# A change to a kernel

A Trainium2 kernel in raw Bass. Each change is traced through the code before it is run; then its result is given, and at the end why.

## The kernel

This version passes the check below. Lines that stand in the diff are not repeated here, as marked.

~~~python
import concourse.bass as bass
from concourse import mybir
from contextlib import ExitStack
TABLES = 26
F = TABLES + 1
D = 128
BATCH = 2048
N1, N2 = 512, 256
S, J = 4, 64
BLOCK = S * J
BLOCKS = BATCH // BLOCK
HALVES = BLOCK // 128
GM = S * F
GW = F - 1
# ... lines 15 to 25 stand in the diff
    for g, n in GROUPS:
        out.append(at)
        at += n * (g + n - 1)
    return out, at
GROUP_AT, ZUSED = group_columns()
ZC = 3
ZW = ZC * 128
A_UNITS = [[("onehot", n) for n in range(NO // 2)],
           [("rows", p) for p in range(6)] + [("bottom", 0)] + [("rows", p) for p in range(6, NR)]]
NA = [len(units) for units in A_UNITS]
C_UNITS = [("columns", q) for q in range(9)] + [("chunk", c) for c in range(ZC)] + \
          [("layer1", 0), ("layer1", 1), ("layer2", 0), ("layer3", 0)]
NC = len(C_UNITS) // 2
NHI = ZC + 4
GSETS = 8
STEPS = [("onehot", 0), ("C", 0), ("C", 1), ("rows", 0), ("C", 2), ("C", 3), ("onehot", (1, 0, 4)), ("C", 4), ("C", 5),
         ("onehot", (1, 4, 8)), ("C", 6), ("C", 7), ("rows", 1), ("C", 8), ("onehot", 2), ("C", 9), ("rows", 2), ("C", 10),
         ("onehot", 3), ("C", 11), ("rows", 3), ("C", 12), ("rows", 4), ("C", 13), ("rows", 5), ("onehot", 4),
         ("bottom", 0), ("onehot", (5, 0, 2)), ("rows", 6), ("C", 14), ("rows", 7), ("onehot", (5, 2, 5)), ("rows", 8),
         ("onehot", (5, 5, 8)), ("rows", 9), ("C", 15)] + [("B", k) for k in range(GSETS)]
FIRST_STEPS = [("onehot", 0), ("rows", 0), ("onehot", 1), ("rows", 1), ("onehot", 2), ("rows", 2), ("onehot", 3),
               ("rows", 3), ("onehot", 4), ("rows", 4), ("onehot", 5), ("rows", 5), ("bottom", 0)] + \
# ... lines 48 to 56 stand in the diff
    ACT = mybir.ActivationFunctionType
    ctx = ExitStack()
    with ctx:
        def sb(name, shape, dt=fp32):
            return ctx.enter_context(nc.sbuf_tensor(name, shape, dt))
        def pb(name, shape):
            return ctx.enter_context(nc.psum_tensor(name, shape, fp32))
        def sem(name):
            return ctx.enter_context(nc.semaphore(name))
# ... lines 66 to 74 stand in the diff
        ident = sb("ident", [128, 128])
        XT = sb("XT", [128, J, S, F])
        bottom_hi = sb("bottom_hi", [128, BLOCK], fp32r)
        bottom_lo = sb("bottom_lo", [128, BLOCK], fp32r)
        gram = sb("gram", [GM, J, GW])
# ... lines 80 to 90 stand in the diff
        w2_lo = sb("w2_lo", [128, N1 // 128, N2], fp32r)
# ... lines 92 to 97 stand in the diff
        idx_ready = [sem(f"idx_ready{i}") for i in range(2)]
# ... lines 99 to 106 stand in the diff
        raw_split = sem("raw_split")
        consts_ready = sem("consts_ready")
        vocab_ready = sem("vocab_ready")
        weights_ready = sem("weights_ready")
        pads_set = sem("pads_set")
        a_full = [sem(f"a_full{i}") for i in range(2)]
        a_done = [sem(f"a_done{i}") for i in range(2)]
        g_full = sem("g_full")
        g_part = [sem(f"g_part_{e}") for e in ("vector", "scalar")]
        g_done = [sem(f"g_done{e}") for e in ("vector", "scalar")]
        c_full = [sem(f"c_full{i}") for i in range(2)]
        c_hi_made = sem("c_hi_made")
        h1_split = sem("h1_split")
        c_done = [sem(f"c_done{i}") for i in range(2)]
        out_done = sem("out_done")
        XT_by_feature = XT[:, :, :, :].rearrange("p j s f -> p f s j")
        def xt_views(kind, n):
            if kind == "bottom":
                return XT_by_feature[:, 0:1, :, :], psA[1][:, 0:BLOCK].rearrange("p (f s j) -> p f s j", s=S, j=J)
            a, b = ROWS[n] if kind == "rows" else ONEHOT[2 * n:2 * n + 2]
            src = psA[kind == "rows"][:, 0:2 * BLOCK].rearrange("p (f s j) -> p f s j", s=S, j=J)
            return XT_by_feature[:, a + 1:b + 2:b - a, :, :], src
        def a_count(bank, unit, m):
            return m * NA[bank] + (A_UNITS[bank].index(unit) + 1)
        def as_register(engine, count):
            return count if isinstance(count, int) else engine.to_reg(count)
# ... lines 133 to 145 stand in the diff
            def load_idx(m, at, parity):
                sp.dma_start(idx[parity][:, :, :], ids[bass.ds(at, BLOCK), :].rearrange(
                    "(h p) f -> p h f", p=128)).then_inc(idx_ready[parity], 16)
            def load_bottom(at):
                sp.dma_start(bottom_rows[:, :, :], bottom[bass.ds(at, BLOCK), :].rearrange(
                    "(h p) d -> p h d", p=128)).then_inc(bottom_ready, 16)
            def load_ids(i, at):
                sp.dma_start(ids_bc[:, i, :], ids_by_table[BY_ONEHOT[i]:BY_ONEHOT[i] + 1, bass.ds(at, BLOCK)]
                             .partition_broadcast(128)).then_inc(ids_ready[i], 16)
# ... lines 155 to 162 stand in the diff
                    src = w1_pieces[n - NO - 3] if n > NO + 2 else w2.rearrange("(t p) n -> p t n", p=128)
                    sp.dma_start(raw[:, n % RAW, :].rearrange("p (t n) -> p t n", t=src.shape[1]),
                                 src).then_inc(raw_ready[n % RAW], 32)
            load_idx(0, 0, 0)
            load_piece(0)
            sp.dma_start(vocab_sb[0:VP, :], vocab).then_inc(vocab_ready, 16)
            load_ids(0, 0)
            load_ids(1, 0)
            load_piece(1)
            sp.dma_start(ident[:, :], identity).then_inc(consts_ready, 16)
            load_piece(2)
            for i in range(2, NO + 2):
                load_ids(i, 0)
            load_idx(1, BLOCK, 1)
# ... lines 177 to 209 stand in the diff
                pool.wait_ge(idx_ready[parity], (visit + 1) * 16)
                for p, pair in enumerate(ROWS):
                    if p == EXTRA and not reuse:
                        continue
                    if reuse:
                        count = as_register(pool, a_count(1, ("rows", p), m - 1))
# ... lines 216 to 221 stand in the diff
                                bass.IndirectOffsetOnAxis(ap=idx[parity][:, h, t:t + 1], axis=0),
                            ).then_inc(rows_ready[p], 16)
            gather_block(0, 0, 0, reuse=False)
            gather_block(1, 1, 0)
            with pool.Fori(1, BLOCKS // 2) as i:
                gather_block(i * 2, 0, i)
# ... lines 228 to 233 stand in the diff
                        pe.wait_ge(a_done[0], a_count(0, ("onehot", t // 2), m) - 1)
# ... lines 235 to 246 stand in the diff
                pe.wait_ge(a_done[1], a_count(1, ("bottom", 0), m) - 1)
                if first:
                    pe.wait_ge(consts_ready, 16)
                pe.wait_ge(bottom_ready, (m + 1) * 16)
                for h in range(HALVES):
                    last = nc.tensor.transpose(psA[1][:, h * 128:(h + 1) * 128], bottom_rows[:, h, :], ident[:, :])
                last.then_inc(a_full[1], 1)
            def extra_tables(m):
                pe.wait_ge(a_done[1], a_count(1, ("rows", EXTRA), m) - 1)
# ... lines 256 to 277 stand in the diff
                    for i in range(2):
                        pe.wait_ge(a_done[i], (m + 1) * NA[i])
                if not first or k >= 2:
                    for e in range(2):
                        pe.wait_ge(g_done[e], m * GSETS + k - 1)
                for i in range(8):
                    last = nc.tensor.matmul(psG[k % 2][0:GM, i // 4, (i % 4) * S * GW:(i % 4 + 1) * S * GW],
                                            XT[:, 8 * k + i, :, :].rearrange("p s f -> p (s f)"), XT[:, 8 * k + i, :, 1:F],
                                            start=True, stop=True)
                last.then_inc(g_full, 1)
            def layer(out_rows, w_hi, w_lo, n, features, chunks, ends):
                columns = slice(n * 128, (n + 1) * 128)
                products = [p for t in chunks for hi, lo in [features[t]]
                            for p in ((w_hi[:, t, columns], hi), (w_hi[:, t, columns], lo), (w_lo[:, t, columns], hi))]
                for q, (w, x) in enumerate(products):
                    last = nc.tensor.matmul(out_rows, w, x, start=(ends[0] and q == 0),
                                            stop=(ends[1] and q == len(products) - 1))
                return last
            def phase_c(u, m, first):
                kind, n = C_UNITS[u]
                bank = psC[u % 2]
                bank_free = as_register(pe, m * NC + u // 2)
                if kind == "columns":
                    grams_there = as_register(pe, (m + 1) * GSETS)
                    pe.wait_ge(consts_ready, 16)
                    if n == 0:
                        for i in range(2):
                            pe.wait_ge(g_done[i], grams_there)
                elif kind == "chunk":
                    columns_there = [as_register(pe, m * NC + 5 - i) for i in range(2)]
                    pe.wait_ge(pads_set, 1)
                    if n == 0:
                        for i in range(2):
                            pe.wait_ge(c_done[i], columns_there[i])
                if not first or u >= 2:
                    pe.wait_ge(c_done[u % 2], bank_free)
                if kind == "columns":
                    g0, count = GROUPS[n]
                    for i in range(count):
                        last = nc.tensor.transpose(bank[0:J, i * GM:(i + 1) * GM], gram[:, :, g0 - 1 + i],
                                                   ident[0:GM, 0:GM])
                elif kind == "chunk":
                    for s in range(S):
                        last = nc.tensor.transpose(bank[:, s * J:(s + 1) * J], pairs[:, s, n * 128:(n + 1) * 128],
                                                   ident[0:J, 0:J])
                elif kind == "layer1":
# ... lines 324 to 330 stand in the diff
                    chunk_order = (ZC, 0, 1, 2)
                    for i in range(2):
                        for t in chunk_order:
                            if n == 0 and i == 0 and t < ZC:
                                unit = C_UNITS.index(("chunk", t))
                                pe.wait_ge(c_done[unit % 2], m * NC + (unit // 2 + 1))
                            last = layer(bank[:, i * BLOCK:(i + 1) * BLOCK], w1_hi, w1_lo, 2 * n + i, features,
                                         [t], (t == chunk_order[0], t == chunk_order[-1]))
                elif kind == "layer2":
                    features = [(h1_hi[:, t, :], h1_lo[:, t, :]) for t in range(N1 // 128)]
                    for i in range(2):
                        for t in range(N1 // 128):
                            if i == 0 and t % 2 == 0:
                                pe.wait_ge(h1_split, m * 2 + (t // 2 + 1))
                            elif i == 0:
                                pe.wait_ge(c_done[t // 2], m * NC + 7)
                            last = layer(bank[:, i * BLOCK:(i + 1) * BLOCK], w2_hi, w2_lo, i, features,
                                         [t], (t == 0, t == N1 // 128 - 1))
                else:
                    pe.wait_ge(c_done[0], m * NC + 8)
                    for t in range(N2 // 128):
# ... lines 352 to 358 stand in the diff
                    elif step == "onehot":
                        if isinstance(n, tuple):
                            onehot_table(n[0], m, first, range(n[1], n[2]))
# ... lines 362 to 378 stand in the diff
            rows_to = F * (s + 1)
            src = psG[k % 2][0:rows_to, b, 0:4 * S * GW].rearrange("p (j s g) -> p j s g", s=S, g=GW)[:, :, s, :]
            return gram[0:rows_to, 8 * k + 4 * b:8 * k + 4 * b + 4, :], src
        def parts(k, s, m):
            return (m * GSETS + k) * (S - 1) + (S - s)
        def pair_views(n):
            g0, count = GROUPS[n]
            width = g0 + count - 1
            src = psC[n % 2][0:J, 0:count * GM].rearrange("p (g s f) -> p g s f", s=S, f=F)[:, :, :, 0:width]
            dst = pairs[:, :, GROUP_AT[n]:GROUP_AT[n] + count * width].rearrange("p s (g f) -> p g s f", g=count)
            return dst, src
# ... lines 390 to 406 stand in the diff
                if VK - 1 in slices:
                    last.then_inc(onehot_made[t], 1)
            def split_piece(n):
                hi, lo, lanes = PIECES[n]
                dve.wait_ge(hi_made, n + 1)
                nc.vector.tensor_tensor(lo, raw[0:lanes, n % RAW, :], hi.bitcast(fp32),
                                        ALU.subtract).then_inc(raw_split, 1)
            def phase_a(n, m):
                dve.wait_ge(a_full[0], a_count(0, ("onehot", n), m))
                dst, src = xt_views("onehot", n)
                nc.vector.tensor_copy(dst, src).then_inc(a_done[0], 1)
            def bottom_output(m):
                dve.wait_ge(a_done[1], a_count(1, ("bottom", 0), m))
                nc.vector.tensor_tensor(bottom_lo[:, :].rearrange("p (s j) -> p s j", s=S),
                                        XT[:, :, :, 0].rearrange("p j s -> p s j"),
                                        bottom_hi[:, :].bitcast(fp32).rearrange("p (s j) -> p s j", s=S),
                                        ALU.subtract).then_inc(bottom_split, 1)
            def phase_b(k, m):
                dve.wait_ge(g_full, m * GSETS + k + 1)
                for s in reversed(range(S)):
                    dst, src = gram_views(k, 0, s)
                    if s < S - 1:
                        dve.wait_ge(g_part[0], parts(k, s + 1, m))
                    nc.vector.tensor_copy(dst, src).then_inc(g_part[0] if s else g_done[0], 1)
            def phase_c(u, m):
                kind, n = C_UNITS[u]
                if kind == "chunk":
                    dve.wait_ge(c_hi_made, m * NHI + n + 1)
                    nc.vector.tensor_tensor(pairs_lo[:, n, :], psC[u % 2][:, 0:BLOCK],
                                            pairs_hi[:, n, :].bitcast(fp32), ALU.subtract).then_inc(c_done[u % 2], 1)
                elif kind == "layer1":
                    for i in range(2):
                        dve.wait_ge(c_hi_made, m * NHI + (ZC + 2 * n + i + 1))
                        nc.vector.tensor_tensor(h1_lo[:, 2 * n + i, :], h1[:, i, :], h1_hi[:, 2 * n + i, :].bitcast(fp32),
                                                ALU.subtract).then_inc(c_done[u % 2] if i else h1_split, 1)
                elif u % 2 == 0:
                    dve.wait_ge(c_full[0], m * NC + u // 2 + 1)
                    if kind == "columns":
                        dst, src = pair_views(n)
                        last = nc.vector.tensor_copy(dst, src)
                    else:
                        for i in range(2):
                            last = nc.vector.tensor_scalar(h2[:, i, :], psC[0][:, i * BLOCK:(i + 1) * BLOCK],
                                                           b2_sb[:, i:i + 1], 0.0, ALU.add, ALU.max)
                    last.then_inc(c_done[0], 1)
            def first_block():
                dve.wait_ge(vocab_ready, 16)
                for t in range(NO + 2):
                    split_piece(t)
                    make_onehot(t, 0, first=True)
                    if t in (2, 4):
                        phase_a((t - 2) // 2, 0)
                    if t == NO:
                        bottom_output(0)
# ... lines 461 to 480 stand in the diff
                    elif step == "bottom":
                        bottom_output(m)
                    elif step == "B":
                        phase_b(n, m)
# ... lines 485 to 494 stand in the diff
        def _(act):
            def split_piece(n):
                hi, lo, lanes = PIECES[n]
                act.wait_ge(raw_ready[n % RAW], (n // RAW + 1) * 32)
                nc.scalar.copy(hi, raw[0:lanes, n % RAW, :]).then_inc(hi_made, 1)
            def phase_a(kind, n, m):
                act.wait_ge(a_full[1], a_count(1, (kind, n), m))
                if kind == "bottom":
                    nc.scalar.copy(bottom_hi[:, :], psA[1][:, 0:BLOCK])
                dst, src = xt_views(kind, n)
                nc.scalar.copy(dst, src).then_inc(a_done[1], 1)
            def phase_b(k, m):
                act.wait_ge(g_full, m * GSETS + k + 1)
                for s in reversed(range(S)):
                    dst, src = gram_views(k, 1, s)
# ... lines 510 to 516 stand in the diff
                    nc.scalar.copy(pairs_hi[:, n, :], psC[u % 2][:, 0:BLOCK]).then_inc(c_hi_made, 1)
                elif kind == "layer1":
                    act.wait_ge(c_full[u % 2], m * NC + u // 2 + 1)
                    if n == 1:
                        act.wait_ge(c_done[0], m * NC + 7)
                    for i in range(2):
                        for h in (h1[:, i, :], h1_hi[:, 2 * n + i, :]):
                            last = nc.scalar.activation(h, psC[u % 2][:, i * BLOCK:(i + 1) * BLOCK],
                                                        ACT.Relu, bias=b1_sb[:, 2 * n + i:2 * n + i + 1])
                        last.then_inc(c_hi_made, 1)
                elif u % 2 == 1:
                    act.wait_ge(c_full[1], m * NC + u // 2 + 1)
                    if kind == "columns":
# ... lines 530 to 560 stand in the diff
        width = g0 + count - 1
        for i in range(count):
            for f in range(g0 + i):
                rows[at + i * width + f] = f * F - f * (f + 1) // 2 + (g0 + i - f - 1)
    pairs = F * (F - 1) // 2
    return rows + list(range(pairs, pairs + D))
def kernel(**inputs):
    import numpy as np
    import concourse.bacc as bacc
    from concourse.bass_utils import run_bass_kernel_spmd as run
    nc = bacc.Bacc("TRN2", target_bir_lowering=False, num_devices=1)
    src = np.array(w1_rows())
    w1 = np.zeros((ZW + D, N1), inputs["W_top1"].dtype)
    w1[src >= 0] = np.asarray(inputs["W_top1"])[src[src >= 0]]
    arrays = {
        "bottom": inputs["r_bottom_output"],
        "ids": inputs["ids"],
        "ids_by_table": np.asarray(inputs["ids"]).T,
        **{f"tbl_{t}": inputs[f"tbl_{t}"] for t in range(TABLES)},
        "w1": w1,
        "b1": np.asarray(inputs["b_top1"]).reshape(N1 // 128, 128).T,
        "w2": inputs["W_top2"],
        "b2": np.asarray(inputs["b_top2"]).reshape(N2 // 128, 128).T,
        "w3": np.asarray(inputs["W_top3"]).reshape(N2 // 128, 128).T,
        "identity": np.eye(128, dtype=np.float32),
        "vocab": np.arange(VP * VK, dtype=np.float32).reshape(VP, VK),
    }
    arrays = {f"in_{k}": np.ascontiguousarray(a) for k, a in arrays.items()}
    aps = {k[3:]: nc.dram_tensor(k, a.shape, mybir.dt.from_np(a.dtype), kind="ExternalInput").ap()
           for k, a in arrays.items()}
    out = nc.dram_tensor("out_y", (BATCH, 1), mybir.dt.float32, kind="ExternalOutput").ap()
    dlrm_tower(nc, aps["bottom"], aps["ids"], aps["ids_by_table"], [aps[f"tbl_{t}"] for t in range(TABLES)],
               aps["w1"], aps["b1"], aps["w2"], aps["b2"], aps["w3"], aps["identity"], aps["vocab"], out)
    return run(nc, [arrays], core_ids=[0]).results[0]["out_y"]
~~~

## The check

Each version is built for the chip and then run in the instruction-level simulator with its race detector on. The run must end, and the outputs must be finite and agree with the reference within bounds. A version can fail by a data race, a semaphore race, a deadlock, NaN or inf, wrong values, a read of memory that it has not written, or a refusal by the build. The simulator fills memory that was never written with NaN and refuses most reads of bytes that still belong to an earlier tile.

## Change 1, to the kernel above

~~~diff
--- before.py
+++ after.py
@@ -15,11 +15,13 @@
 ONEHOT = [6, 7, 8, 9, 10, 12]
 RAW = 3
 VP, VK = 125, 8
-BUFFER = [0, 1, 2, 3, 0, 1, 2, 3]
+BUFFER = [0, 1, 2, 3, 0, 1, 2, 3, 2]
 ROWS = [(0, 1), (2, 3), (4, 5), (11, 13), (14, 15), (17, 18), (16, 21), (19, 20), (22, 23), (24, 25)]
 NO, NR = len(ONEHOT), len(ROWS)
 EXTRA = 6
-BY_ONEHOT = ONEHOT + list(ROWS[EXTRA])
+SHARED = 8
+SHARED_TABLE = NO + 2
+BY_ONEHOT = ONEHOT + list(ROWS[EXTRA]) + [ROWS[SHARED][0]]
 GROUPS = [(g, 3) for g in range(1, 25, 3)] + [(25, 2)]
 def group_columns():
     at, out = 0, []
@@ -48,9 +50,10 @@
               [("rows", p) for p in range(EXTRA, NR)] + [("B", k) for k in range(GSETS)]
 LAST_OF_UNIT = [(1, 4, 8), 3, (5, 5, 8)]
 ALL = range(VK)
-MAKE = {("C", 12): [(4, 0, ALL)], ("C", 13): [(5, 0, ALL)], ("bottom", 0): [(2, 1, ALL)], ("rows", 6): [(3, 1, ALL)],
-        ("C", 15): [(0, 1, ALL)], **{("B", k): [(1, 1, [k])] for k in range(GSETS)}}
-MADE_AHEAD = 4
+MAKE = {**{("C", k): [(2, 0, [k])] for k in range(VK)}, ("C", 12): [(4, 0, ALL)], ("C", 13): [(5, 0, ALL)],
+        ("bottom", 0): [(SHARED_TABLE, 0, ALL)], ("rows", 6): [(3, 1, ALL)], ("C", 15): [(0, 1, ALL)],
+        **{("B", k): [(1, 1, [k])] for k in range(GSETS)}}
+MADE_AHEAD = (3, 0, 1)
 def dlrm_tower(nc, bottom, ids, ids_by_table, tables, w1, b1, w2, b2, w3, identity, vocab, out):
     fp32, fp32r, i32 = mybir.dt.float32, mybir.dt.float32r, mybir.dt.int32
     ALU = mybir.AluOpType
@@ -66,9 +69,8 @@
         idx = [sb(f"idx{i}", [128, HALVES, TABLES], i32) for i in range(2)]
         rows = sb("rows", [128, NR, 2, HALVES, D])
         bottom_rows = sb("bottom_rows", [128, HALVES, D])
-        ids_bc = sb("ids_bc", [128, NO + 2, BLOCK], i32)
+        ids_bc = sb("ids_bc", [128, len(BY_ONEHOT), BLOCK], i32)
         onehot = sb("onehot", [128, max(BUFFER) + 1, VK, BLOCK], fp32r)
-        raw = sb("raw", [128, RAW, VK * D])
         table_hi = sb("table_hi", [128, NO, VK * D], fp32r)
         table_lo = sb("table_lo", [128, NO, VK * D], fp32r)
         vocab_sb = sb("vocab_sb", [128, VK])
@@ -80,11 +82,11 @@
         pairs = sb("pairs", [J, S, ZW])
         pairs_hi = sb("pairs_hi", [128, ZC, BLOCK], fp32r)
         pairs_lo = sb("pairs_lo", [128, ZC, BLOCK], fp32r)
-        h1 = sb("h1", [128, 2, BLOCK])
         h1_hi = sb("h1_hi", [128, N1 // 128, BLOCK], fp32r)
         h1_lo = sb("h1_lo", [128, N1 // 128, BLOCK], fp32r)
         h2 = sb("h2", [128, N2 // 128, BLOCK])
-        y = raw[0:1, 0:BATCH // (VK * D), :].rearrange("p a b -> p (a b)")
+        h1 = h2
+        y = sb("y", [1, 2, BLOCK])
         w1_hi = sb("w1_hi", [128, N1 // 128, N1], fp32r)
         w1_lo = sb("w1_lo", [128, N1 // 128, N1], fp32r)
         w2_hi = sb("w2_hi", [128, N1 // 128, N2], fp32r)
@@ -92,6 +94,9 @@
         w3_sb = sb("w3_sb", [128, N2 // 128])
         b1_sb = sb("b1_sb", [128, N1 // 128])
         b2_sb = sb("b2_sb", [128, N2 // 128])
+        with nc.sbuf_tensor("raw", [128, RAW, VK * D], fp32) as raw:
+            pass
+        shared = sb("shared", [128, 2, VK * D], fp32r)
         psA = [pb(f"psA{i}", [128, 512]) for i in range(2)]
         psG = [pb(f"psG{i}", [128, 2, 512]) for i in range(2)]
         psC = [pb(f"psC{i}", [128, 512]) for i in range(2)]
@@ -99,8 +104,8 @@
         rows_ready = [sem(f"rows_ready{p}") for p in range(NR)]
         bottom_ready = sem("bottom_ready")
         bottom_split = sem("bottom_split")
-        ids_ready = [sem(f"ids_ready{i}") for i in range(NO + 2)]
-        onehot_made = [sem(f"onehot_made{t}") for t in range(NO + 2)]
+        ids_ready = [sem(f"ids_ready{i}") for i in range(len(BY_ONEHOT))]
+        onehot_made = [sem(f"onehot_made{t}") for t in range(len(BY_ONEHOT))]
         onehot_used = [sem(f"onehot_used{t}") for t in range(NO)]
         raw_ready = [sem(f"raw_ready{i}") for i in range(RAW)]
         hi_made = sem("hi_made")
@@ -133,13 +138,17 @@
         def table_parts(t):
             if t < NO:
                 return table_hi[0:VP, t, :], table_lo[0:VP, t, :]
+            if t == SHARED_TABLE:
+                return [shared[0:VP, i, :] for i in (0, 1)]
             at = 2 * (t - NO)
             return [w[0:VP, at:at + 2, :].rearrange("p t n -> p (t n)") for w in (w1_hi, w1_lo)]
         def two_d(w):
             return w.rearrange("p t n -> p (t n)")
         w1_pieces = w1.rearrange("(i t p) n -> i p t n", i=2, p=128)
         PIECES = [(*table_parts(t), VP) for t in range(NO + 2)] + [(two_d(w2_hi[:, :, :]), two_d(w2_lo[:, :, :]), 128)] + \
-                 [(two_d(w1_hi[:, i:i + 2, :]), two_d(w1_lo[:, i:i + 2, :]), 128) for i in (0, 2)]
+                 [(two_d(w1_hi[:, i:i + 2, :]), two_d(w1_lo[:, i:i + 2, :]), 128) for i in (0, 2)] + \
+                 [(*table_parts(SHARED_TABLE), VP)]
+        assert (len(PIECES) - 1) % RAW == RAW - 1
         block = ctx.enter_context(nc.Block())
         @block.sync
         def _(sp):
@@ -155,8 +164,8 @@
             def load_piece(n):
                 if n >= RAW:
                     sp.wait_ge(raw_split, n - RAW + 1)
-                if n < NO + 2:
-                    src = tables[BY_ONEHOT[n]].rearrange("(p k) d -> p (k d)", k=VK)
+                if n < NO + 2 or n == len(PIECES) - 1:
+                    src = tables[BY_ONEHOT[min(n, SHARED_TABLE)]].rearrange("(p k) d -> p (k d)", k=VK)
                     sp.dma_start(raw[0:112, n % RAW, :], src[0:112, :]).then_inc(raw_ready[n % RAW], 16)
                     sp.dma_start(raw[112:VP, n % RAW, :], src[112:VP, :]).then_inc(raw_ready[n % RAW], 16)
                 else:
@@ -177,33 +186,45 @@
             load_bottom(0)
             for n in range(RAW, NO + 2):
                 load_piece(n)
-            for i in range(MADE_AHEAD):
+            for i in (2,) + MADE_AHEAD:
                 sp.wait_ge(onehot_made[i], 1)
                 load_ids(i, BLOCK)
+            load_ids(SHARED_TABLE, BLOCK)
             for n in range(NO + 2, len(PIECES)):
                 load_piece(n)
             sp.dma_start(w3_sb[:, :], w3).then_inc(weights_ready, 16)
             sp.dma_start(b1_sb[:, :], b1).then_inc(weights_ready, 16)
             sp.dma_start(b2_sb[:, :], b2).then_inc(weights_ready, 16)
-            def refill(m, parity, more=2):
-                for i in range(MADE_AHEAD, NO):
-                    sp.wait_ge(onehot_made[i], m + 1)
-                    load_ids(i, (m + 1) * BLOCK)
+            def store_y(m, parity):
+                sp.wait_ge(c_done[1], (m + 1) * NC)
+                sp.dma_start(out[bass.ds(m * BLOCK, BLOCK), :].rearrange("b o -> o b"),
+                             y[:, parity, :]).then_inc(out_done, 16)
+            def refill(m, i, odd, running=True, more=2):
+                for t in (2, 4, 5)[not running:]:
+                    sp.wait_ge(onehot_made[t], m + 1)
+                    load_ids(t, (m + 1) * BLOCK)
                 sp.wait_ge(a_full[1], a_count(1, ("bottom", 0), m))
                 load_bottom((m + 1) * BLOCK)
+                if odd:
+                    sp.wait_ge(onehot_made[SHARED_TABLE], i + 1)
+                    load_ids(SHARED_TABLE, (m + 2) * BLOCK)
                 if more >= 2:
-                    for i in (2, 3, 0, 1):
-                        sp.wait_ge(onehot_made[i], m + 2)
-                        load_ids(i, (m + 2) * BLOCK)
+                    for t in MADE_AHEAD:
+                        sp.wait_ge(onehot_made[t], m + 2)
+                        load_ids(t, (m + 2) * BLOCK)
                     sp.wait_ge(rows_ready[NR - 1], (m + 1) * 64)
-                    load_idx(m + 2, (m + 2) * BLOCK, parity)
-            with sp.Fori(0, BLOCKS // 2 - 1) as i:
-                refill(i * 2, 0)
-                refill(i * 2 + 1, 1)
-            refill(BLOCKS - 2, 0, 1)
-            sp.wait_ge(c_done[1], BLOCKS * NC)
-            sp.dma_start(out.rearrange("b o -> o b"), y[:, :]).then_inc(out_done, 16)
-            sp.wait_ge(out_done, 16)
+                    load_idx(m + 2, (m + 2) * BLOCK, odd)
+                if running:
+                    store_y(m - 1, 1 - odd)
+            refill(0, 0, 0, running=False)
+            refill(1, 0, 1)
+            with sp.Fori(1, BLOCKS // 2 - 1) as i:
+                refill(i * 2, i, 0)
+                refill(i * 2 + 1, i, 1)
+            refill(BLOCKS - 2, BLOCKS // 2 - 1, 0, more=1)
+            store_y(BLOCKS - 2, 0)
+            store_y(BLOCKS - 1, 1)
+            sp.wait_ge(out_done, BLOCKS * 16)
         @block.gpsimd
         def _(pool):
             def gather_block(m, parity, visit, reuse=True):
@@ -216,6 +237,8 @@
                         pool.wait_ge(idx_ready[parity], 16)
                         pool.wait_ge(a_full[1], count)
                     for n, t in enumerate(pair):
+                        if (p, n) == (SHARED, 0) and parity == 1:
+                            continue
                         for h in range(HALVES):
                             nc.gpsimd.indirect_dma_start(
                                 rows[:, p, n, h, :], None, tables[t],
@@ -228,6 +251,12 @@
                 gather_block(i * 2 + 1, 1, i)
         @block.tensor
         def _(pe):
+            def onehot_products(features, t, slices):
+                for k in slices:
+                    for q, part in enumerate(table_parts(t)):
+                        last = nc.tensor.matmul(features, part[:, k * D:(k + 1) * D], onehot[0:VP, BUFFER[t], k, :],
+                                                start=(k == 0 and q == 0), stop=(k == VK - 1 and q == 1))
+                return last
             def onehot_table(t, m, first, slices=ALL):
                 if 0 in slices:
                     if t % 2 == 0 and not (first and t == 0):
@@ -235,12 +264,7 @@
                     if first:
                         pe.wait_ge(raw_split, t + 1)
                     pe.wait_ge(onehot_made[t], m + 1)
-                for k in slices:
-                    for part in (table_hi, table_lo):
-                        last = nc.tensor.matmul(psA[0][:, t % 2 * BLOCK:(t % 2 + 1) * BLOCK],
-                                                part[0:VP, t, k * D:(k + 1) * D], onehot[0:VP, BUFFER[t], k, :],
-                                                start=(k == 0 and part is table_hi),
-                                                stop=(k == VK - 1 and part is table_lo))
+                last = onehot_products(psA[0][:, t % 2 * BLOCK:(t % 2 + 1) * BLOCK], t, slices)
                 if VK - 1 in slices:
                     last.then_inc(a_full[0] if t % 2 == 1 else onehot_used[t], 1)
             def bottom_output(m, first):
@@ -256,22 +280,27 @@
                 for i, t in enumerate((NO, NO + 1)):
                     pe.wait_ge(raw_split, t + 1)
                     pe.wait_ge(onehot_made[t], 1)
-                    for k in range(VK):
-                        for q, part in enumerate(table_parts(t)):
-                            last = nc.tensor.matmul(psA[1][:, i * BLOCK:(i + 1) * BLOCK], part[:, k * D:(k + 1) * D],
-                                                    onehot[0:VP, BUFFER[t], k, :],
-                                                    start=(k == 0 and q == 0), stop=(k == VK - 1 and q == 1))
+                    last = onehot_products(psA[1][:, i * BLOCK:(i + 1) * BLOCK], t, ALL)
                 last.then_inc(a_full[1], 1)
-            def gathered_rows(p, m, first):
+            def gathered_rows(p, m, i, odd, first):
                 if not (first and p == 0):
                     pe.wait_ge(a_done[1], a_count(1, ("rows", p), m) - 1)
                 if first:
                     pe.wait_ge(consts_ready, 16)
-                pe.wait_ge(rows_ready[p], (m + (p != EXTRA)) * 64)
-                for i in range(2):
+                if p == SHARED and odd:
+                    pe.wait_ge(raw_split, len(PIECES))
+                    pe.wait_ge(onehot_made[SHARED_TABLE], i + 1)
+                    onehot_products(psA[1][:, 0:BLOCK], SHARED_TABLE, ALL)
+                if p == EXTRA:
+                    pe.wait_ge(rows_ready[p], m * 64)
+                elif p == SHARED:
+                    pe.wait_ge(rows_ready[p], i * 96 + (96 if odd else 64))
+                else:
+                    pe.wait_ge(rows_ready[p], (m + 1) * 64)
+                for n in range(1 if p == SHARED and odd else 0, 2):
                     for h in range(HALVES):
-                        last = nc.tensor.transpose(psA[1][:, (i * HALVES + h) * 128:(i * HALVES + h + 1) * 128],
-                                                   rows[:, p, i, h, :], ident[:, :])
+                        last = nc.tensor.transpose(psA[1][:, (n * HALVES + h) * 128:(n * HALVES + h + 1) * 128],
+                                                   rows[:, p, n, h, :], ident[:, :])
                 last.then_inc(a_full[1], 1)
             def phase_b(k, m, first):
                 if k == 0:
@@ -324,7 +353,7 @@
                     if n == 0:
                         pe.wait_ge(bottom_split, m + 1)
                         if first:
-                            pe.wait_ge(raw_split, len(PIECES))
+                            pe.wait_ge(raw_split, len(PIECES) - 1)
                             pe.wait_ge(weights_ready, 3 * 16)
                     features = [(pairs_hi[:, t, :], pairs_lo[:, t, :]) for t in range(ZC)] + \
                                [(bottom_hi[:, :], bottom_lo[:, :])]
@@ -352,7 +381,7 @@
                         last = nc.tensor.matmul(bank[0:1, 0:BLOCK], w3_sb[:, t:t + 1], h2[:, t, :],
                                                 start=(t == 0), stop=(t == N2 // 128 - 1))
                 last.then_inc(c_full[u % 2], 1)
-            def block_steps(m, first=False, second=False):
+            def block_steps(m, i, odd, first=False, second=False):
                 for step, n in FIRST_STEPS if first else STEPS:
                     if first and (step, n) == ("rows", EXTRA):
                         extra_tables(m)
@@ -362,17 +391,18 @@
                         else:
                             onehot_table(n, m, first)
                     elif step == "rows":
-                        gathered_rows(n, m, first)
+                        gathered_rows(n, m, i, odd, first)
                     elif step == "bottom":
                         bottom_output(m, first)
                     elif step == "B":
                         phase_b(n, m, first)
                     elif not first:
                         phase_c(n, m - 1, second)
-            block_steps(0, first=True)
-            block_steps(1, second=True)
-            with pe.Fori(2, BLOCKS) as m:
-                block_steps(m)
+            block_steps(0, 0, 0, first=True)
+            block_steps(1, 0, 1, second=True)
+            with pe.Fori(1, BLOCKS // 2) as i:
+                block_steps(i * 2, i, 0)
+                block_steps(i * 2 + 1, i, 1)
             for u in range(len(C_UNITS)):
                 phase_c(u, BLOCKS - 1, False)
         def gram_views(k, b, s):
@@ -390,17 +420,25 @@
         @block.vector
         def _(dve):
             nc.vector.memset(pairs[:, :, ZUSED:], 0.0).then_inc(pads_set, 1)
-            def make_onehot(t, m, slices=ALL, first=False):
-                before = [u for u in range(NO + 2 if first else NO) if BUFFER[u] == BUFFER[t]]
-                at = before.index(t)
+            def make_onehot(t, m, slices=ALL, first=False, visit=None):
                 if 0 in slices:
-                    dve.wait_ge(ids_ready[t], (m + 1) * 16)
-                if 0 in slices and not (first and at == 0):
-                    used, of_block = (before[at - 1], m) if at else (before[-1], m - 1)
-                    if used % 2 == 1:
-                        dve.wait_ge(a_full[0], a_count(0, ("onehot", used // 2), of_block))
+                    dve.wait_ge(ids_ready[t], (m + 1 if visit is None else visit + 1) * 16)
+                if 0 in slices and not (first and t < 4):
+                    if t == SHARED_TABLE:
+                        dve.wait_ge(onehot_used[2], m + 1)
+                    elif t == 2 and not first:
+                        dve.wait_ge(a_full[1], a_count(1, ("rows", SHARED), m - 1))
+                    elif t == 3 and not first:
+                        dve.wait_ge(a_full[0], a_count(0, ("onehot", 1), m - 1))
+                    elif t >= 4:
+                        if t % 2 == 1:
+                            dve.wait_ge(a_full[0], a_count(0, ("onehot", (t - 4) // 2), m))
+                        else:
+                            dve.wait_ge(onehot_used[t - 4], m + 1)
+                    elif t == 0:
+                        dve.wait_ge(onehot_used[4], m)
                     else:
-                        dve.wait_ge(onehot_used[used], of_block + 1)
+                        dve.wait_ge(a_full[0], a_count(0, ("onehot", 2), m - 1))
                 for k in slices:
                     last = nc.vector.tensor_scalar(onehot[0:VP, BUFFER[t], k, :], ids_bc[0:VP, t, :],
                                                    vocab_sb[0:VP, k:k + 1], None, ALU.is_equal)
@@ -461,20 +499,23 @@
                 phase_a(2, 0)
                 split_piece(NO + 2)
                 dve.wait_ge(a_full[1], a_count(1, ("rows", EXTRA), 0))
-                make_onehot(2, 1)
                 make_onehot(3, 1)
                 split_piece(NO + 3)
                 make_onehot(0, 1)
                 split_piece(NO + 4)
+                split_piece(NO + 5)
                 for k in range(GSETS):
                     make_onehot(1, 1, [k])
                     phase_b(k, 0)
-            def block_steps(m, second=False, final=False):
+            def block_steps(m, i, odd, second=False, final=False):
                 if second:
                     dve.wait_ge(weights_ready, 3 * 16)
                 for step, n in STEPS:
                     for t, ahead, slices in MAKE.get((step, n), []):
-                        if not (final and ahead):
+                        if t == SHARED_TABLE:
+                            if odd:
+                                make_onehot(t, m, visit=i)
+                        elif not (final and ahead):
                             make_onehot(t, m + ahead, slices)
                     if step == "onehot" and n in LAST_OF_UNIT:
                         phase_a(LAST_OF_UNIT.index(n), m)
@@ -485,10 +526,12 @@
                     elif step == "C":
                         phase_c(n, m - 1)
             first_block()
-            block_steps(1, second=True)
-            with dve.Fori(2, BLOCKS - 1) as m:
-                block_steps(m)
-            block_steps(BLOCKS - 1, final=True)
+            block_steps(1, 0, 1, second=True)
+            with dve.Fori(1, BLOCKS // 2 - 1) as i:
+                block_steps(i * 2, i, 0)
+                block_steps(i * 2 + 1, i, 1)
+            block_steps(BLOCKS - 2, BLOCKS // 2 - 1, 0)
+            block_steps(BLOCKS - 1, BLOCKS // 2 - 1, 1, final=True)
             for u in range(len(C_UNITS)):
                 phase_c(u, BLOCKS - 1)
         @block.scalar
@@ -510,7 +553,7 @@
                     if s < S - 1:
                         act.wait_ge(g_part[1], parts(k, s + 1, m))
                     nc.scalar.copy(dst, src).then_inc(g_part[1] if s else g_done[1], 1)
-            def phase_c(u, m):
+            def phase_c(u, m, parity, wait_stored=True):
                 kind, n = C_UNITS[u]
                 if kind == "chunk":
                     act.wait_ge(c_full[u % 2], m * NC + u // 2 + 1)
@@ -530,31 +573,38 @@
                         dst, src = pair_views(n)
                         last = nc.scalar.copy(dst, src)
                     else:
-                        last = nc.scalar.copy(y[:, bass.ds(m * BLOCK, BLOCK)], psC[1][0:1, 0:BLOCK])
+                        if wait_stored:
+                            act.wait_ge(out_done, (m - 1) * 16)
+                        last = nc.scalar.copy(y[:, parity, :], psC[1][0:1, 0:BLOCK])
                     last.then_inc(c_done[1], 1)
-            def block_steps(m, first=False, second=False):
+            def block_steps(m, odd, first=False, second=False, early=False):
                 if second:
                     act.wait_ge(weights_ready, 3 * 16)
                 if first:
                     for n in range(4):
                         split_piece(n)
                 SPLIT_HERE = [("rows", 1), ("rows", 2), ("rows", 3), ("rows", 4), ("rows", EXTRA),
-                              ("rows", EXTRA + 2), ("rows", EXTRA + 3)]
+                              ("rows", EXTRA + 2), ("rows", EXTRA + 3), ("B", 0)]
                 for step, n in FIRST_STEPS if first else STEPS:
                     if first and (step, n) in SPLIT_HERE:
+                        if n == 0:
+                            act.wait_ge(raw_split, len(PIECES) - 2)
                         split_piece(4 + SPLIT_HERE.index((step, n)))
                     if step in ("rows", "bottom"):
                         phase_a(step, n, m)
                     elif step == "B":
                         phase_b(n, m)
                     elif step == "C" and not first:
-                        phase_c(n, m - 1)
-            block_steps(0, first=True)
-            block_steps(1, second=True)
-            with act.Fori(2, BLOCKS) as m:
-                block_steps(m)
+                        phase_c(n, m - 1, 1 - odd, wait_stored=not early)
+            block_steps(0, 0, first=True)
+            block_steps(1, 1, second=True, early=True)
+            block_steps(2, 0, early=True)
+            block_steps(3, 1)
+            with act.Fori(2, BLOCKS // 2) as i:
+                block_steps(i * 2, 0)
+                block_steps(i * 2 + 1, 1)
             for u in range(len(C_UNITS)):
-                phase_c(u, BLOCKS - 1)
+                phase_c(u, BLOCKS - 1, 1)
 def w1_rows():
     rows = [-1] * ZW
     for (g0, count), at in zip(GROUPS, GROUP_AT):
~~~

### Trace

1. Hunks in order.
 - BUFFER, SHARED = 8, SHARED_TABLE = 8: table 22 gets one-hot buffer 2.
 - MAKE, MADE_AHEAD: table 2 is made in slices during its own block; the shared table is made at "bottom".
 - Buffers: ids_bc has 9 rows, h1 becomes h2, y is [1, 2, 256], raw is opened and released, and shared follows it.
 - Semaphores: ids_ready and onehot_made get 9 entries.
 - PIECES gains piece 11, which load_piece loads.
 - SP: refill is rewritten, and store_y increments out_done once per block.
 - Pool: odd blocks skip gather (8, 0).
 - PE: onehot_products, and gathered_rows with i and odd.
 - DVE: make_onehot waits, split_piece(11), loops by pairs.
 - ACT: phase_c takes a parity and waits on out_done; piece 11 is split at ("B", 0).

2. Space. The per-partition bytes are idx 416, rows 20480, bottom_rows 1024, ids_bc 9216, onehot 32768, table_hi and table_lo 49152, vocab 32, ident 512, XT 27648, bottom pair 2048, gram 6656, pairs 6144, pairs_hi and pairs_lo 6144, h1 pair 8192, h2 2048, y 2048, w1 16384, w2 8192, small vectors 32, raw 12288. The total is 211424. The Trainium skill's SBUF page leaves about 208 KiB, so it fits by about 1,400 bytes.

3. Can shared destroy raw data still needed? If the released space is reused, shared covers raw slots 0 and 1. Piece 11 uses slot 2 (11 % 3), as the assert says. Slot 0 last holds piece 9. ACT waits `raw_split` >= 10 before writing shared[0], so pieces 0 to 9 have been split. Slot 1 last holds piece 10. DVE reads it in split_piece(10), then writes shared[1] in split_piece(11), on the same in-order engine; ACT's own read of piece 10 precedes hi_made 11, which DVE awaited. Load 11 waits raw_split >= 9, which comes before DVE needs it. There is no cycle: ACT at B0 needs 10, and DVE reaches 10 after hi_made 10.

4. Is h1 = h2 safe? In block m, layer 2's DVE write of h2 waits c_full[0], whose PE work waited h1_split and c_done for layer 1, so the h1 reads are over. The next block's ACT write to h1 waits c_full[0] of unit 12, issued by PE after layer 3 read h2; matmuls complete in program order. Ordered.

5. One-hot buffer 2. In block 0 it holds table 2, then table 6 after onehot_used[2] >= 1. For block 1, table 2 waits a_full[1] at rows 8 of block 0, which follows the extra tables. In block 1 the shared table waits onehot_used[2] >= 2. In block 2, table 2 waits rows 8 of block 1, where PE read the shared one-hot. Buffers 0, 1 and 3: t = 0 waits onehot_used[4] >= m, t = 1 waits unit 2 of m-1, t = 3 waits unit 1 of m-1 (plus the explicit extra wait in block 0), t = 4 waits onehot_used[0] >= m+1, t = 5 waits unit 0. Each names the previous reader.

6. Id loads. Table 2: block 0, block 1 in the prologue, then refill(1) to refill(6) load blocks 2 to 7, each after onehot_made[2] >= m+1. Shared: the prologue loads block 1, and refill(1), (3), (5) load 3, 5, 7; the waits are 16, 32, 48, 64. Tables 3, 0, 1 load block m+2 from refill(0) to refill(5). Counts agree.

7. Gathers. rows_ready[8] receives 64 in an even block and 32 in an odd one. Waits are 64, 96 for i = 0, 160, 192 for i = 1, and 352, 384 for i = 3. PE fills psA[1] columns 0:256 from the shared products and 256:512 from table 23's transposes, after a_done[1]. The order matches xt_views for (22, 23). raw_split >= 12 covers shared. That table 22 has 1000 rows rests on inputs not printed.

8. y values and loops. Block m writes y slot m % 2, and store_y reads the same slot after c_done[1] >= (m+1)*8. refill(1) stores block 0, refill(6) stores block 5, then 6 and 7; out_done totals 128. ACT's tail for block 7 needs 96, and the stores through 5 have no cycle back to it.

9. Does `act.wait_ge(out_done, (m - 1) * 16)` prove that the store of m-2 has finished? At m = 2, ACT is about to overwrite y[:, 0] and waits for 16. Store 0 was issued at the end of refill(1), and store 1 at the end of refill(2) after c_done[1] >= 16. No wait on out_done stands between them on SP. ACT's write of block 1 had `wait_stored` False, so it did not await store 0 either. ACT reaches block 2's layer 3 only at C15 of block 3, and SP may have issued store 1 by then. Both stores can be in flight.

10. Following that further: the DMA page says two in-flight DMAs sharing a semaphore can let the earlier wait pass on a mixture of increments, and that DMAs of one issuing queue do not complete in FIFO order. Part of store 0's 16 plus part of store 1's can give 16. At a middle trip, m = 4 waits 48 with stores 2 and 3 possibly both pending: writing block 3 waited only for 32, stores 0 and 1. The final m = 7 waits 96 with stores 5 and 6 in the same position. No line closes this. The kernel's idx_ready is split by parity and raw_ready by slot; out_done is one semaphore for two y slots.

11. Do the other DMA waits share the defect? bottom_ready reloads follow a_full; ids reloads follow onehot_made; rows_ready regathers follow a_full; weights_ready waits for its full 48. All those loads are consumed before the next is issued, or awaited as a whole, so out_done stands alone.

12. Weighing. Space, aliasing, buffer reuse and counts close. The remaining fault is the intermediate wait on out_done, met by increments of two unordered stores. The forecast is that the race detector reports a semaphore race there; a pass is possible if it treats stores from one queue as completing in order. The next riskiest item, shared over raw, is closed by `act.wait_ge(raw_split, len(PIECES) - 2)` and DVE order.

Verdict before the run: it fails with a semaphore race (chance of passing: 32 in 100).

### Result

The version failed with a data race.

~~~text
RaceCondition: Single-core race (core 0)
WRITE(shared) without proper synchronization with prior op READ(raw) which is DVE instruction #96, but this WRITE is only synchronized with DVE instructions through #87.
Prior Instruction I-2872 : DVE TensorTensor wait:S[hi_made]>=11 out=[dt.float32r@w1_lo_set+1024:[[2048, 128], [1, 1024]]] in=[dt.float32@raw_set+1024:[[3072, 128], [1, 1024]], dt.float32@w1_hi_set+1024:[[2048, 128], [1, 1024]]] op=AluOpType.subtract  update:S[raw_split]++1
Current Instruction I-2874 : DVE TensorTensor wait:S[hi_made]>=12 out=[dt.float32r@shared_set+1024:[[2048, 125], [1, 1024]]] in=[dt.float32@raw_set+2048:[[3072, 125], [1, 1024]], dt.float32@shared_set:[[2048, 125], [1, 1024]]] op=AluOpType.subtract  update:S[raw_split]++1
~~~

## Trying a fix

I-2872 is split_piece(10): it waits for hi_made 11 and reads raw from element 1024, slot 10 % 3 = 1. I-2874 is split_piece(11): it waits for hi_made 12 and writes shared from element 1024, which lies on that slot because shared takes raw's released space. The READ is DVE instruction #96; the WRITE is synchronized only through #87. Step 3 relied on DVE's order, which is no completion wait. ACT's raw_split wait covers ten splits, not the eleventh. The line opening shared after raw set this off. DVE must await raw_split 11; ACT's wait already protects shared[0]. Waiting at ACT for 11 would close it only through hi_made. Separately, steps 9 and 10 leave stores m-2 and m-1 unordered on out_done; store_y must await each store.

~~~diff
--- before.py
+++ after.py
@@ -200,4 +200,5 @@
                 sp.dma_start(out[bass.ds(m * BLOCK, BLOCK), :].rearrange("b o -> o b"),
                              y[:, parity, :]).then_inc(out_done, 16)
+                sp.wait_ge(out_done, (m + 1) * 16)
             def refill(m, i, odd, running=True, more=2):
                 for t in (2, 4, 5)[not running:]:
@@ -448,4 +449,6 @@
                 hi, lo, lanes = PIECES[n]
                 dve.wait_ge(hi_made, n + 1)
+                if n == len(PIECES) - 1:
+                    dve.wait_ge(raw_split, n)
                 nc.vector.tensor_tensor(lo, raw[0:lanes, n % RAW, :], hi.bitcast(fp32),
                                         ALU.subtract).then_inc(raw_split, 1)
~~~

For n = 11, raw_split 11 proves that split_piece(10) has finished reading slot 1; its increment does not depend on piece 11, so no cycle arises. In store_y, each later store is issued after the counts that ACT awaits, so its increments cannot race. SP waits only for its own transfer. Space is unchanged. The remaining risk is another hidden fault in the rewritten loops or one-hot waits, which recounting did not show. Chance of passing: 80 in 100.

The patched version passed the check.

The run confirms that both additions together pass; it was not run on a chip. The `raw_split` wait cures the fault and gives up only the unwaited step between two splits. The need for the `out_done` wait is not proven by a run. The `out_done` wait orders more than needed: SP issues its next loads only after the store has landed, where a wait ahead of the next store would do. The closing `sp.wait_ge(out_done, BLOCKS * 16)` is now redundant.

## Why change 1 failed

The deciding rule is the check's own: program order on the Vector queue does not show that an earlier instruction's read is over. A write over the same bytes needs a wait that can be met only once that read has completed, directly or through another engine's count; when one engine issues both, it needs such a wait or an explicit drain between the two.

Before the change, `raw` kept its space to the end of the kernel. Its slots were refilled by DMA after SP's wait on `raw_split`, and the Vector queue never wrote them.

Harm on a chip is unclear. The Trainium skill's VectorE page measures stale read-after-write between consecutive Vector instructions, but this is a write after a read.

The trace in hindsight. Step 3 found the right bytes and the right pair, then closed it with "on the same in-order engine", which took issue order for completion order. Step 12 repeats the slip by calling the reuse closed by "DVE order".

Steps 9 and 10 name a different hazard, and their reasoning holds. A store's increment that a wait on earlier stores did not count is safe only when ordered after the wait or after the increments counted, and in the failing version store m-1 was ordered after neither. Whether the checker would have flagged it is not known, since the first run stopped earlier. The patched version does not have it: SP waits for each store before it issues the next. The space sum of step 2, 211424 bytes, recounts correctly.

To carry over. When a new buffer reuses the bytes of a released one, follow each new write's waits to the completion of every earlier read or write of those bytes, and do this even when both instructions are on the Vector engine, since this check does not accept its program order.
